# A change to a kernel

A Trainium2 kernel in raw Bass. Each change is traced through the code before it is run; then its result is given, and at the end why.

## The inputs

The reference program's inputs, by name, type and shape:

~~~text
x: float32 [32, 64, 128]
ctx_1024: float32 [32, 64, 128]
mask_BxS2_bf1: bool [32, 64]
L0_xattn_sa_wq: float32 [128, 1024]
L0_xattn_sa_bq: float32 [1024]
L0_xattn_sa_wk: float32 [128, 1024]
L0_xattn_sa_bk: float32 [1024]
L0_xattn_sa_wv: float32 [128, 1024]
L0_xattn_sa_bv: float32 [1024]
L0_xattn_sa_wo: float32 [1024, 128]
L0_xattn_sa_bo: float32 [128]
L0_xattn_ca_wq: float32 [128, 1024]
L0_xattn_ca_bq: float32 [1024]
L0_xattn_ca_wk: float32 [128, 1024]
L0_xattn_ca_bk: float32 [1024]
L0_xattn_ca_wv: float32 [128, 1024]
L0_xattn_ca_bv: float32 [1024]
L0_xattn_ca_wo: float32 [1024, 128]
L0_xattn_ca_bo: float32 [128]
L0_xattn_ffn_w1: float32 [128, 512]
L0_xattn_ffn_b1: float32 [512]
L0_xattn_ffn_w2: float32 [512, 128]
L0_xattn_ffn_b2: float32 [128]
L0_xattn_ln1_g: float32 [128]
L0_xattn_ln1_b: float32 [128]
L0_xattn_ln2_g: float32 [128]
L0_xattn_ln2_b: float32 [128]
L0_xattn_ln3_g: float32 [128]
L0_xattn_ln3_b: float32 [128]
L1_xattn_Wq: float32 [128, 1024]
L1_xattn_Wk: float32 [128, 1024]
L1_xattn_Wv: float32 [128, 1024]
L1_xattn_Wo: float32 [1024, 128]
L1_xattn_ln_gamma: float32 [128]
L1_xattn_ln_beta: float32 [128]
~~~

## The kernel

This version passes the check below. Parts that the changes do not touch are left out, as marked.

~~~python
from contextlib import ExitStack
import numpy as np
import concourse.bass as bass
from concourse import mybir
ALU = mybir.AluOpType
ACT = mybir.ActivationFunctionType
F32 = mybir.dt.float32
F32R = mybir.dt.float32r
BF16 = mybir.dt.bfloat16
AX_X = mybir.AxisListType.X
B, S, E = 32, 64, 128
H, D = 16, 64
PAIRS = H // 2
UNITS = B // 2
CU = 2
CT = CU * 128
LAYERS = 3
N = LAYERS * UNITS
FFN = 512
FC = FFN // 128
HALF = PAIRS // 2
NEG = -1.0e30
BANKS = 4
FIRST, END = -2, N + 2
def projected(u):
    g = u // 2 + 1
    return g if g < N // 2 else None
def ffn_chunk(u):
    g = (u - 5) // 2
    return g if u % 2 and UNITS // 2 <= g < UNITS else None
def attends(u):
    return 0 <= u < N
def turns(u):
    return 0 <= u - 1 < N
def finishes(u):
    return 0 <= u - 2 < N
def rotary(u):
    return projected(u) is not None and projected(u) * 2 // UNITS == 2
def split_heads(u):
    return 2 * UNITS <= u < N
def heads_in_ring(u):
    return finishes(u) and u >= 2 * UNITS
def turned_in(u):
    return projected(u + 1) if u % 2 else projected(u)
def turn_in_step(g):
    return 2 * g - 3 if by_head(2 * g - 2) else 2 * g - 2
def split_in(u):
    g = projected(u + 1)
    return g if u % 2 and g is not None and g * CU < 2 * UNITS else None
def by_head(u):
    return attends(u) and rotary(u)
def defers(u):
    return by_head(u) and u > 2 * UNITS - 1
def masked_by_scalar(u):
    return u % 2 == 1 and 0 < u < 2 * UNITS - 1
def turned_by(u):
    return "AA" if by_head(u) or u >= N - 2 else "DD"
def rest_by_scalar(u):
    return by_head(u) and by_head(u + 1)
def gain_step(f):
    return f + 1 if f >= 2 * UNITS - 3 else f
def gained(u):
    return next((f for f in (u - 1, u) if ffn_chunk(f) is not None and gain_step(f) == u), None)
def fills(u):
    heads = [("O", b, "D" if u >= N and b else "A") for b in range(2)] if heads_in_ring(u) else []
    turn_in = [("T", 0, "AD")] if u % 2 == 0 and UNITS <= 2 * (u // 2 + 1) and projected(u) is not None and not by_head(u) else []
    values = [("V", j, "A") for j in range(2)] if attends(u) else []
    probabilities = [("P", j, turned_by(u)[j]) for j in range(2)] if turns(u) and not defers(u) else []
    deferred = [("PP", j, "A") for j in range(2)] if defers(u - 1) else []
    result = [("Y", 0, "D")] if finishes(u) else []
    project = []
    if projected(u) is not None:
        name = "K" if u % 2 else "Q"
        for j in range(4):
            project.append((name + "r", j, "D") if rotary(u) else (name, j, ("AAAD" if u == FIRST else "ADAD" if u < 0 else "AAAA")[j]))
    next_in = [("T", 0, "AD")] if u % 2 and by_head(u + 1) else []
    if by_head(u):
        ffn = [("FT", 0, "AD")], [("F1", 0, "A"), ("F1", 1, "A")], [("F2", 0, "D")]
        into, inside, outof = ffn if ffn_chunk(u) is not None else ([], [], [])
        if not heads:
            return into + project + result + values + inside + outof + probabilities + next_in
        return deferred + into + project[:2] + heads + project[2:] + values + inside + result + outof + probabilities + next_in
    if ffn_chunk(u) is not None:
        return [("FT", 0, "AD")] + values + probabilities + [("F1", 0, "A"), ("F1", 1, "A")] + project + [("F2", 0, "D")] \
            + result + next_in
    if u == N - 2:
        return deferred + values + heads + probabilities + result
    if u % 2:
        return heads + values + probabilities + project + result
    return deferred + heads + turn_in + values + probabilities + project[:3] + result + project[3:]
class Tally:
    def __init__(self, events):
        self.events = {u: [tuple(e) for e in events(u)] for u in range(FIRST, END)}
    def before(self, u):
        return sum(len(self.events[v]) for v in range(FIRST, u))
    def at(self, u, *event):
        return self.before(u) + self.events[u].index(event) + 1
FILL = Tally(lambda u: [(n, j) for n, j, _ in fills(u)])
EMPTY_A = Tally(lambda u: [(n, j) for n, j, who in fills(u) if "A" in who])
EMPTY_D = Tally(lambda u: [(n, j) for n, j, who in fills(u) if "D" in who])
ALL_FILLS = [(u, n, j, who) for u in range(FIRST, END) for n, j, who in fills(u)]
SCORED = Tally(lambda u: [()] if attends(u) else [])
SHIFTED = Tally(lambda u: [(0,), (1,)] if attends(u) and not by_head(u) else [])
MASKED_BANK = Tally(lambda u: [(0,), (1,)] if masked_by_scalar(u + 1) else [])
EXPED = Tally(lambda u: [(0,), (1,)] if attends(u) else [])
NORMED = Tally(lambda u: ([(0,)] if rest_by_scalar(u) else [(0,), (1,)]) if attends(u) else [])
NORMED_REST = Tally(lambda u: [()] if rest_by_scalar(u) else [])
WEIGHTED = Tally(lambda u: [()] if finishes(u) and not heads_in_ring(u) else [])
HEADED = Tally(lambda u: [(0,), (1,)] if finishes(u) and not heads_in_ring(u) else [])
def by_vector(u):
    return u == END - 1
def vector_steps(u):
    steps = []
    for name, at, *of in vector_order(u):
        if name == "max":
            steps += [("max", at)] + ([("eighth",)] if by_head(u) and not split_heads(u) and at else [])
        elif name == "sum":
            steps += [("sum",), ("recip",)] + ([] if split_heads(u) else [("rinv",)])
        elif name == "fstat":
            steps += [("fstat", 0), ("fstat", 1), ("fmv", 0), ("fmv", 1)]
        elif name in ("fgain", "fout"):
            steps += [(name, 0), (name, 1)]
        elif name == "empty" and fills(of[0] if of else u)[at][0] == "Y":
            y = of[0] if of else u
            steps += [("stat", y), ("mv", y)] + ([("gain",), ("out",)] if by_vector(u) else [])
    return steps
LN_STEPS = ["eps", "rstd", "mr", "scaled", "norm", "gain"]
def residual_steps(u):
    return [("rbias",), ("rbo",), ("res",)] if finishes(u) and u - 2 < 2 * UNITS else []
PSTEP = Tally(lambda u: residual_steps(u)
# ... lines 131 to 133 left out
def rotations(name, j):
    return (0, 1) if (name, j) == ("Kr", 3) else (1,)
ROTATED = Tally(lambda u: [(n, j, v) for n, j, _ in fills(u) if n[1:] == "r" for v in rotations(n, j)])
def stat_step(u):
    return N - 1 if u == N - 2 else u
def vector_order(u):
    emptied = [("empty", at) for at, (_, _, who) in enumerate(fills(u)) if "D" in who]
    if not attends(u):
        weights = [("weights", 0), ("weights", 1)]
        return weights + emptied if u == FIRST else emptied + weights[1:] if u < 0 else emptied
    before = [("norm", j, u - 1) for j in range(1 if rest_by_scalar(u - 1) else 2)] if by_head(u - 1) else []
    maxima = [("max", 0)] + ([] if split_heads(u) else [("max", 1)])
    fgain = [("fgain", 0)] if gained(u) is not None else []
    fout = [("fout", 0)] if ffn_chunk(u - 2) is not None else []
    names = [fills(u)[at][0] for _, at in emptied]
    def those(*wanted):
        return [e for e, n in zip(emptied, names) if n in wanted]
    weights, more_weights = [("weights", 0)], [("weights", 1)]
    ffn = those("F2")
    stat = [("fstat", 0)] if ffn else []
    if by_head(u):
        late, fout = (fout, []) if ffn else ([], fout)
        rotated, end = those("Qr", "Kr"), before + [("sum", 0)] + more_weights + late
        if not split_heads(u):
            return fout + fgain + maxima + those("FT") + rotated + those("Y") + end + ffn + those("T") + stat
        return fout + fgain + maxima + those("FT") + rotated + end + those("Y") + ffn + those("T") + stat
    if u == N - 2:
        return maxima + [("shift", 0), ("shift", 1)] + before + [("sum", 0)]
    if u == N - 1:
        late = [("empty", len(fills(N - 2)) - 1, N - 2)]
        return maxima + [("shift", 0), ("shift", 1)] + late + [("norm", 0, u - 1), ("norm", 1, u - 1), ("sum", 0),
                                                               ("norm", 0, u), ("norm", 1, u)] + those("Y")
    head = maxima + before + those("FT") + ([] if u % 2 else those("T")) + [("shift", 0), ("shift", 1)] + those("P")
    if by_head(u + 1):
        return head + [("sum", 0), ("norm", 0, u)] + weights + [("norm", 1, u)] + fout + ffn + those("Y") + more_weights + those("T") + stat
    if u % 2:
        return head + [("sum", 0), ("norm", 0, u), ("norm", 1, u)] + weights + fout + ffn + stat + fgain + those("Y")
    return head + [("sum", 0), ("norm", 0, u), ("norm", 1, u)] + weights + those("Y")
VSTEP = Tally(vector_steps)
def scalar_order(u):
    emptied = [(at, n, j) for at, (n, j, who) in enumerate(fills(u)) if "A" in who]
    first = ("PP",) if attends(u) and u >= N - 2 else ("PP", "O", "FT", "V")
    ahead = [e for e in emptied if e[1] in first or e[1] == "T" and u % 2 == 0]
    return ahead, [e for e in emptied if e not in ahead]
def build(nc, a, out):
    ctx = ExitStack()
    with ctx:
        def sb(name, shape, dt=F32):
            return ctx.enter_context(nc.sbuf_tensor(name, shape, dt))
        def psum(name):
            return ctx.enter_context(nc.psum_tensor(name, [128, 512], F32))
        def sem(name):
            return ctx.enter_context(nc.semaphore(name))
        X = sb("X", [128, UNITS, E])
# ... lines 188 to 194 left out
        w_lo = [sb(f"w{n}_lo", [128, H * D], F32R) for n in "qkv"]
        wo = sb("wo", [128, 2, PAIRS, E])
        w1_hi = sb("w1_hi", [128, FFN], F32R)
        w1_lo = sb("w1_lo", [128, FFN], F32R)
        w2 = sb("w2", [128, FC, E])
        columns = sb("columns", [128, 6 * PAIRS + FC])
# ... lines 201 to 206 left out
        eye_bf = sb("eye_bf", [128, 128], BF16)
# ... lines 208 to 218 left out
        headsT = sb("headsT", [128, PAIRS, 2, S])
# ... lines 220 to 235 left out
        x2T_lo = sb("x2T_lo", [128, CT], F32R)
        hT = sb("hT", [128, FC, CT])
        w1_raw = hT[:, 0:2, :].rearrange("e c f -> e (c f)")
        fres = sb("fres", [128, 2, E])
        fz = sb("fz", [128, 2, E])
# ... lines 241 to 243 left out
        ps_a = ctx.enter_context(nc.psum_tensor("ps_a", [128, 4, 512], F32))
# ... lines 245 to 283 left out
        def weight(layer, which):
            return a[prefix[layer] + (("w" if layer < 2 else "W") + which)]
        def rows(ap):
            return ap.partition_broadcast(128)
        N_CONST = 2
        EYES, CAUSAL, W1_SPLIT = 4, 7, 9
        MULTIPLIED = 4
        BIAS_STEPS = (1, 5)
        READY = 4
        FIRST_MASKED, FIRST_VALID, MASKED, FOLD = 2, 4, 6, 18
        VALID = {4: (0, slice(4, 10), 8), 5: (0, slice(10, 16), 10), 6: (1, slice(0, 8), 12), 7: (1, slice(8, 16), 14)}
        def parts_ready(layer, n):
            return layer + (2 if n < 2 else 1)
        def new_weights(u, after_input=False):
            if u < 0:
                return {(-2, False): (0, 0), (-2, True): (0, 1), (-1, True): (0, 2)}.get((u, after_input))
            return {(UNITS - 3, False): (1, 0), (UNITS - 2, False): (1, 1),
                    (2 * UNITS - 3, False): (2, 0), (2 * UNITS - 3, True): (2, 1), (2 * UNITS - 1, True): (2, 2)}\
                .get((u, after_input))
        def inputs_of(g):
            layer, place = g * CU // UNITS, g % (UNITS // CU)
            x = (xT_hi[:, g % 2, :, :], xT_lo[:, g % 2, :, :])
            return x, (cT_hi[:, place, :, :], cT_lo[:, place, :, :]) if layer else x
        def by_unit(columns):
            return columns.rearrange("e (u t) -> e u t", u=CU)
        def turned(j):
            a, b = (turn[:, j % 2, k, :].rearrange("d (h t) -> d h t", h=2) for k in range(2))
            return a, b[:, ::-1, :]
        def products(layer):
            return turn[:, layer, :, :].rearrange("d a (p e) -> d (a p) e", e=E)
        def ring(u, at):
            return ps_p[(FILL.before(u) + at) % BANKS]
        def head_bank(u, b):
            return ring(u, head_at(u) + b) if heads_in_ring(u) else ps_a[:, 2 + b, :]
        def head_at(u):
            return [n for n, _, _ in fills(u)].index("O")
        @block.sync
        def _(sp):
            tokens = a["x"].rearrange("(u b) s e -> (b s) u e", b=2)
            turned_x, context = (a[n].rearrange("e (g u t) -> e g u t", u=CU, t=2 * S) for n in ("x_turned", "ctx_turned"))
            first, second = slice(0, H * D // 2), slice(H * D // 2, H * D)
            sp.dma_start(raw[:, 0, :, :], turned_x[:, 0, :, :]).then_inc(raw_loaded[0], 16)
            for n in range(2):
                sp.dma_start(w_raw[n][:, first], weight(0, "qk"[n])[:, first]).then_inc(half_loaded[n], 16)
                sp.dma_start(w_raw[n][:, second], weight(0, "qk"[n])[:, second]).then_inc(w_loaded[n], 16)
            sp.dma_start(columns[:, :], a["columns"]).then_inc(first_loaded, 16)
            for b in range(2):
                sp.dma_start(mask_u8[64 * b:64 * b + 64, :, :, :], a["masks"][b].partition_broadcast(64)).then_inc(mask_loaded, 16)
            sp.dma_start(w_raw[2][:, :], weight(0, "v")).then_inc(w_loaded[2], 16)
            sp.dma_start(raw[:, 1, :, :], turned_x[:, 1, :, :]).then_inc(raw_loaded[1], 16)
            for layer in range(2):
                sp.dma_start(wo[:, layer, :, :], weight(layer, "o").rearrange("(p r) e -> r p e", r=128))\
                  .then_inc(wo_loaded, 16)
            sp.dma_start(raw[:, 2:UNITS // CU, :, :], turned_x[:, 2:UNITS // CU, :, :]).then_inc(raw_loaded[2], 16)
            sp.dma_start(across[:, :, :], rows(a["across"])).then_inc(const_loaded, 16)
            sp.dma_start(X[:, :, :], tokens).then_inc(x_loaded, 16)
            sp.dma_start(rope[:, :, :, :], a["rope"]).then_inc(const_loaded, 16)
            sp.dma_start(w1_raw, a["L0_xattn_ffn_w1"]).then_inc(w1_loaded, 16)
            sp.dma_start(w2[:, :, :], a["L0_xattn_ffn_w2"].rearrange("(c r) e -> r c e", r=128)).then_inc(w2_loaded, 16)
            result = out.rearrange("(u b) s e -> (b s) u e", b=2)
            for u in range(1, END + 1):
                if u in (1, UNITS + 1):
                    layer = u // UNITS
                    for n in range(3):
                        sp.wait_ge(w_ready[n], parts_ready(layer, n))
                        sp.dma_start(w_raw[n][:, :], weight(layer + 1, "qkv"[n])).then_inc(w_loaded[n], 16)
                if u == UNITS + 3:
                    sp.wait_ge(filled, FILL.at(UNITS + 1, "Y", 0))
                    sp.dma_start(wo[:, 0, :, :], weight(2, "o").rearrange("(p r) e -> r p e", r=128)).then_inc(wo_loaded, 16)
                if split_in(u) is not None and split_in(u) < UNITS // CU:
                    g = split_in(u)
                    if u == 1:
                        sp.wait_ge(first_split, 2)
                    sp.wait_ge(inputs_split, 2 * g)
                    of = slice(0 if u == 1 else g, g + 1)
                    sp.dma_start(raw[:, of, :, :], context[:, of, :, :]).then_inc(context_loaded, 16)
                done = u - 3
                if 2 * UNITS <= done < N:
                    if by_vector(u - 1):
                        sp.wait_ge(dve_step, VSTEP.at(u - 1, "out"))
                    else:
                        sp.wait_ge(pool_step, PSTEP.at(u - 1, "out", 0))
                    v = done % 2
                    sp.dma_start(result[:, done % UNITS:done % UNITS + 1, :], y_out[:, v:v + 1, :]).then_inc(stored[v], 16)
            for v in range(2):
                sp.wait_ge(stored[v], 16 * UNITS // 2)
        @block.tensor
        def _(pe):
            mm = nc.tensor.matmul
            def split_product(dst, w, x):
                mm(dst, w[0], x[0], start=True, stop=False)
                mm(dst, w[0], x[1], start=False, stop=False)
                return mm(dst, w[1], x[0], start=False, stop=True)
            def scores(u):
                par, v, layer = u // 2 % 2, u % 2, u // UNITS
                if by_head(u - 1):
                    pe.wait_ge(exped, EXPED.before(u))
                elif SHIFTED.before(u):
                    pe.wait_ge(shifted, SHIFTED.before(u))
                if layer == 2:
                    if u == 2 * UNITS:
                        pe.wait_ge(setup_dve, FOLD)
                        pe.wait_ge(headed, HEADED.before(u))
                    for i in range(4):
                        for b in range(2):
                            of = slice(32 * i, 32 * i + 32)
                            own = (i // 2) ^ b
                            m = mask[of, 1, u % UNITS, own:own + 1, :]
                            mm(ps_a[64 * b:64 * b + 64, i ^ b, 0:256], fold[of, :], m.broadcast_to([32, 4, S]),
                               start=True, stop=False, skip_group_check=True)
                    pe.wait_ge(rotated, ROTATED.at(u - 1 - v, "Kr", 3, v))
                    for quad in range(H // 4):
                        for half in range(2):
                            for i in range(4):
                                for b in range(2):
                                    t = (2 * v + b) * S
                                    of = slice(32 * i, 32 * i + 32)
                                    last = mm(ps_a[64 * b:64 * b + 64, i ^ b, 64 * quad:64 * quad + 64],
                                              qT[of, par, 2 * quad + half, t:t + S], kT[of, par, 2 * quad + half, t:t + S],
                                              start=False, stop=half == 1, skip_group_check=True)
                    last.then_inc(scored, 1)
                    return
                if masked_by_scalar(u):
                    pe.wait_ge(masked, MASKED_BANK.at(u - 1, 1))
                else:
                    for h in range(2):
                        for b in range(2):
                            of = slice(64 * h, 64 * h + 64)
                            m = mask[of, 0 if layer == 0 else 1, u % UNITS, h ^ b:(h ^ b) + 1, :]
                            mm(ps_a[64 * b:64 * b + 64, h ^ b, :], eye_bf[of, of], m.broadcast_to([64, 8, S]),
                               start=True, stop=False, skip_group_check=True)
                if v == 0:
                    out_of_bank(u - 1, "K", 2)
                    out_of_bank(u - 1, "K", 3)
                for p in range(PAIRS):
                    for h in range(2):
                        for b in range(2):
                            t = (2 * v + b) * S
                            of = slice(64 * h, 64 * h + 64)
                            last = mm(ps_a[64 * b:64 * b + 64, h ^ b, 64 * p:64 * p + 64],
                                      qT[of, par, p, t:t + S], kT[of, par, p, t:t + S],
                                      start=False, stop=True, skip_group_check=True)
                last.then_inc(scored, 1)
            def weight_values(u):
                w, last = u - 2, None
                for j in range(2):
                    if defers(u - 1):
                        out_of_bank(u, "PP", j)
                    else:
                        out_of_bank(u - 1, "P", j)
                if heads_in_ring(u):
                    for b in range(2):
                        bank_free(u, head_at(u) + b)
                for p in range(PAIRS):
                    for g in range(2):
                        for b in range(2):
                            c = g ^ b
                            of = slice(64 * g, 64 * g + 64)
                            q = 128 * (p % HALF) + 64 * b
                            before, last = last, mm(head_bank(u, b)[64 * c:64 * c + 64, 64 * p:64 * p + 64],
                                      vv[of, w % 2, c, p, :], probsT[of, p // HALF, q:q + 64],
                                      start=True, stop=True, skip_group_check=True)
                if heads_in_ring(u):
                    before.then_inc(filled, 1)
                    last.then_inc(filled, 1)
                else:
                    last.then_inc(weighted, 1)
            def out_of_bank(u, name, j):
                who = {(n, k): w for n, k, w in fills(u)}[name, j]
                if "A" in who:
                    pe.wait_ge(act_emptied, EMPTY_A.at(u, name, j))
                if "D" in who:
                    pe.wait_ge(dve_emptied, EMPTY_D.at(u, name, j))
            def bank_free(u, at):
                n = FILL.before(u) + at
                if n >= BANKS:
                    was_u, was_name, was_j, who = ALL_FILLS[n - BANKS]
                    if "A" in who:
                        pe.wait_ge(act_emptied, EMPTY_A.at(was_u, was_name, was_j))
                    if "D" in who:
                        pe.wait_ge(dve_emptied, EMPTY_D.at(was_u, was_name, was_j))
            def fill(u, at, name, j):
                bank = ring(u, at)
                bank_free(u, at)
                if name == "T":
                    g = turned_in(u)
# ... lines 470 to 474 left out
                    for k in range(CU):
                        last = nc.tensor.transpose(bank[:, 128 * k:128 * k + 128], X[:, first + k, :], eye[:, :])
                elif name == "V":
                    if j == 0 and u % UNITS == 0:
# ... lines 479 to 483 left out
                    w = [s[:, :].rearrange("e (p h d) -> e p h d", h=2, d=D)[:, :, j, :] for s in (w_hi[2], w_lo[2])]
                    mm(bank[:, :], x[0], w[0], start=True, stop=False)
                    mm(bank[:, :], x[0], w[1], start=False, stop=False)
                    last = mm(bank[:, :], x[1], w[0], start=False, stop=True)
                elif name in ("P", "PP"):
                    unit = u - len(name)
                    if rest_by_scalar(unit) and j == 1:
                        pe.wait_ge(normed_rest, NORMED_REST.at(unit))
                    else:
                        pe.wait_ge(normed, NORMED.at(unit, j))
                    for pp in range(HALF):
                        at_head = 2 * (HALF * j + pp)
                        last = nc.tensor.transpose(bank[:, 128 * pp:128 * pp + 128],
                                                   probs[:, unit % 2, at_head:at_head + 2, :].rearrange("q h k -> q (h k)"),
                                                   eye[:, :])
                elif name[0] in "QK":
                    n_w = "QK".index(name[0])
                    g = projected(u)
                    x = [s[:, :, 0:2 * S] for s in inputs_of(g)[n_w]]
# ... lines 503 to 506 left out
                    elif j == 0:
                        pe.wait_ge(act_emptied, EMPTY_A.at(turn_in_step(g), "T", 0))
                        pe.wait_ge(dve_emptied, EMPTY_D.at(turn_in_step(g), "T", 0))
                    if j == 0:
                        if g * CU % UNITS == 0:
                            pe.wait_ge(w_ready[n_w], parts_ready(g * CU // UNITS, n_w) - (1 if g == 0 else 0))
                    if (j, g) == (2, 0):
                        pe.wait_ge(w_ready[n_w], 2)
                    for k in range(2):
                        of = slice(256 * j + k, 256 * j + 256, 2) if name[1:] == "r" else slice(128 * (2 * j + k), 128 * (2 * j + k) + 128)
                        last = split_product(by_unit(bank[:, CT * k:CT * k + CT]),
                                             [s[:, of] for s in (w_hi[n_w], w_lo[n_w])], x)
                elif name == "Y":
                    if heads_in_ring(u):
                        for b in range(2):
                            out_of_bank(u, "O", b)
                    else:
                        pe.wait_ge(headed, HEADED.at(u, 1))
                    layer = (u - 2) // UNITS
                    if u - 2 in (0, 2 * UNITS):
                        pe.wait_ge(wo_loaded, 32 if layer < 2 else 48)
                    for p in range(PAIRS):
                        last = mm(bank[:, 0:E], headsT[:, p, :, :].rearrange("r b q -> r (b q)"), wo[:, layer % 2, p, :],
                                  start=(p == 0), stop=(p == PAIRS - 1))
                elif name == "FT":
                    pe.wait_ge(pool_step, PSTEP.at(u - 2, "out", 0))
                    for v in range(2):
                        k = (u - 5 + v) % 4
                        last = nc.tensor.transpose(bank[:, 128 * v:128 * v + 128], x2[:, k, :], eye[:, :])
                elif name == "F1":
                    if j == 0:
                        pe.wait_ge(setup_pool, W1_SPLIT)
                        pe.wait_ge(act_emptied, EMPTY_A.at(u, "FT", 0))
                        pe.wait_ge(dve_emptied, EMPTY_D.at(u, "FT", 0))
                    for k in range(2):
                        c = 2 * j + k
                        last = split_product(bank[:, CT * k:CT * k + CT],
                                             [s[:, 128 * c:128 * c + 128] for s in (w1_hi, w1_lo)],
                                             (x2T_hi[:, :], x2T_lo[:, :]))
                else:
                    pe.wait_ge(act_emptied, EMPTY_A.at(u, "F1", 1))
                    pe.wait_ge(w2_loaded, 16)
                    for v in range(2):
                        for c in range(FC):
                            last = mm(bank[:, E * v:E * v + E], hT[:, c, 128 * v:128 * v + 128], w2[:, c, :],
                                      start=(c == 0), stop=(c == FC - 1))
                last.then_inc(filled, 1)
            def bias_of_values(layer):
                pe.wait_ge(multiplied, MULTIPLIED * (layer + 1))
                mm(ps_a[:, 2 + layer, 0:E], valid[:, 2, 0:1].broadcast_to([128, 128]), products(layer)[:, 0, :],
                   start=True, stop=True).then_inc(bvwo_done, 1)
            def keep_clock(n):
                for _ in range(n):
                    mm(ps_a[:, 0, 0:128], eye[:, :], eye[:, :], start=True, stop=True)
            pe.wait_ge(setup_pool, EYES)
            keep_clock(8)
            for u in range(FIRST, END):
                if u in (0, READY):
                    pe.wait_ge(setup_dve, MASKED if u else FIRST_MASKED)
                if attends(u) and u != N - 1:
                    scores(u)
                if u - 1 in BIAS_STEPS:
                    pe.wait_ge(bvwo_read, BIAS_STEPS.index(u - 1) + 1)
                if finishes(u) and not heads_in_ring(u):
                    weight_values(u)
                for at, (name, j, _) in enumerate(fills(u)):
                    if (u, name, j) == (N - 2, "Y", 0):
                        scores(N - 1)
                    if (name, j) == ("O", 0):
                        weight_values(u)
                    elif name != "O":
                        fill(u, at, name, j)
                if u in BIAS_STEPS:
                    bias_of_values(BIAS_STEPS.index(u))
        @block.scalar
        def _(act):
            def empty(u, at, name, j):
                bank = ring(u, at)
                act.wait_ge(filled, FILL.before(u) + at + 1)
                if name == "O":
                    ins = nc.scalar.activation(headsT[:, :, j, :], bank[:, :].rearrange("r (p q) -> r p q", q=S), ACT.Copy)
                elif name == "T":
                    g = turned_in(u)
                    ins = nc.scalar.activation(inputs_of(g)[0][0][:, :, 0:2 * S], by_unit(bank[:, 0:CT]), ACT.Copy)
                elif name == "FT":
                    ins = nc.scalar.activation(x2T_hi[:, :], bank[:, 0:CT], ACT.Copy)
                elif name == "V":
                    if u == N - 2:
                        act.wait_ge(filled, FILL.at(u, "O", 1))
                    ins = nc.scalar.activation(vv[:, u % 2, j, :, :].rearrange("k p d -> k (p d)"), bank[:, :], ACT.Copy)
                elif name in ("P", "PP"):
                    ins = nc.scalar.activation(probsT[:, j, :], bank[:, :], ACT.Copy)
                elif name in ("Q", "K"):
                    g = projected(u)
                    to, bias = (qT, bq) if name == "Q" else (kT, bk)
                    for k in range(2):
                        p = 2 * j + k
                        ins = nc.scalar.activation(to[:, g % 2, p, :], bank[:, CT * k:CT * k + CT], ACT.Identity,
                                                   bias=bias[:, g * CU // UNITS, p:p + 1])
                elif name == "F1":
                    for k in range(2):
                        c = 2 * j + k
                        ins = nc.scalar.activation(hT[:, c, :], bank[:, CT * k:CT * k + CT], ACT.Relu,
                                                   bias=b1[:, c:c + 1])
                ins.then_inc(act_emptied, 1)
            def heads_out(u):
                act.wait_ge(weighted, WEIGHTED.at(u))
                for b in range(2):
                    nc.scalar.activation(headsT[:, :, b, :], head_bank(u, b).rearrange("r (p q) -> r p q", q=S), ACT.Copy)\
                      .then_inc(headed, 1)
            def exponentials(u, j):
                if j == 0 and defers(u - 1):
                    act.wait_ge(filled, FILL.at(u, "PP", 1))
                if by_head(u):
                    act.wait_ge(dve_step, VSTEP.at(u, "max", 0) if split_heads(u) else VSTEP.at(u, "eighth"))
                    for n in range(8 * j, 8 * j + 8):
# ... lines 623 to 625 left out
                        else:
                            scale, bank, k = float(D) ** -0.5, n % 2, n // 2
                            at = PAIRS * bank + k
                        ins = nc.scalar.activation(probs[:, u % 2, n, :], ps_a[:, bank, 64 * k:64 * k + 64], ACT.Exp,
                                                   bias=top[:, at:at + 1], scale=scale)
                    ins.then_inc(exped, 1)
                    return
                act.wait_ge(shifted, SHIFTED.at(u, j))
# ... lines 634 to 639 left out
            def put_masks(u):
                act.wait_ge(setup_dve, FIRST_MASKED if u < READY else MASKED)
                m = mask[:, u // UNITS, u % UNITS, 0:1, :].broadcast_to([128, PAIRS, S])
                for j in range(2):
                    act.wait_ge(shifted, SHIFTED.at(u - 1, j))
                    nc.scalar.activation(ps_a[:, j, :].rearrange("q (p k) -> q p k", k=S), m, ACT.Copy).then_inc(masked, 1)
            def normalise_rest(u):
                act.wait_ge(dve_step, VSTEP.at(u, "recip" if split_heads(u) else "rinv"))
                factor = inv if split_heads(u) else rinv
                for n in range(8, 16):
                    ins = nc.scalar.activation(probs[:, u % 2, n, :], probs[:, u % 2, n, :], ACT.Copy,
                                               scale=factor[:, u % 2, n:n + 1])
                ins.then_inc(normed_rest, 1)
            def split_high(u, after_input=False):
                if new_weights(u, after_input) is None:
                    return
                layer, n = new_weights(u, after_input)
                if layer == 0 and n < 2:
                    act.wait_ge(half_loaded[n], 16)
                    nc.scalar.activation(w_hi[n][:, 0:H * D // 2], w_raw[n][:, 0:H * D // 2], ACT.Copy).then_inc(w_hi_ready[n], 1)
                    act.wait_ge(w_loaded[n], 16)
                    nc.scalar.activation(w_hi[n][:, H * D // 2:H * D], w_raw[n][:, H * D // 2:H * D], ACT.Copy)\
                      .then_inc(w_hi_ready[n], 1)
                    return
                act.wait_ge(w_loaded[n], 16 * (layer + 1))
                if layer:
                    if not after_input:
                        act.wait_ge(filled, FILL.before(u))
                    else:
                        act.wait_ge(filled, FILL.at(u, "K", 3) if n == 1 else FILL.at(u, "V", 1))
                ins = nc.scalar.activation(w_hi[n][:, :], w_raw[n][:, :], ACT.Copy)
                ins.then_inc(w_hi_ready[n], 1)
            for u in range(FIRST, END):
                if u != FIRST:
                    split_high(u)
                if u == 2:
                    act.wait_ge(const_loaded, 16 * N_CONST)
                if by_head(u):
                    if finishes(u) and not heads_in_ring(u):
                        heads_out(u)
                    waiting = list(range(2))
                    for at, (name, j, who) in enumerate(fills(u)):
                        if "A" not in who:
                            continue
                        while waiting and ((name, j) == ("V", 0) or (name, j) == ("O", 0) and len(waiting) == 2):
                            exponentials(u, waiting.pop(0))
                        empty(u, at, name, j)
                        if (name, j) == (("F1", 1) if ffn_chunk(u) is not None else ("V", 1)):
                            split_high(u, after_input=True)
                            if by_head(u - 1):
                                normalise_rest(u - 1)
                    continue
                ahead, behind = scalar_order(u)
                if u == FIRST:
                    act.wait_ge(raw_loaded[0], 16)
                    nc.scalar.activation(xT_hi[:, 0, :, 0:2 * S], raw[:, 0, :, :], ACT.Copy).then_inc(first_split, 1)
                    split_high(u)
                    split_high(u, after_input=True)
                    act.wait_ge(first_loaded, 16)
                if finishes(u) and not heads_in_ring(u):
                    heads_out(u)
                for at, name, j in ahead:
# ... lines 702 to 707 left out
                for at, name, j in behind:
                    empty(u, at, name, j)
                    if (name, j) == ("K", 3) or (name, j, u) == ("K", 2, -1):
                        split_high(u, after_input=True)
                if u in BIAS_STEPS:
                    layer = BIAS_STEPS.index(u)
                    act.wait_ge(bvwo_done, layer + 1)
                    nc.scalar.activation(bvwo[:, layer, :], ps_a[:, 2 + layer, 0:E], ACT.Copy).then_inc(bvwo_read, 1)
        @block.vector
        def _(dve):
            V = nc.vector
            def empty(u, at):
                name, j, _ = fills(u)[at]
                bank = ring(u, at)
                if name[1:] == "r":
                    if j >= 2:
# ... lines 724 to 730 left out
                if name == "T":
                    g = turned_in(u)
                    hi, lo = inputs_of(g)[0]
                    ins = V.tensor_tensor(lo[:, :, 0:2 * S], by_unit(bank[:, 0:CT]), hi[:, :, 0:2 * S].bitcast(F32),
                                          ALU.subtract)
                elif name == "FT":
                    ins = V.tensor_tensor(x2T_lo[:, :], bank[:, 0:CT], x2T_hi[:, :].bitcast(F32), ALU.subtract)
                elif name in ("Q", "K"):
                    g = projected(u)
                    to, bias = (qT, bq) if name == "Q" else (kT, bk)
                    for k in range(2):
                        p = 2 * j + k
                        ins = V.tensor_scalar(to[:, g % 2, p, :], bank[:, CT * k:CT * k + CT],
                                              bias[:, g * CU // UNITS, p:p + 1], None, ALU.add)
                elif name[1:] == "r":
                    ins = V.tensor_tensor(turn[:, j % 2, :, :].rearrange("d a (h b t) -> d a h b t", h=2, t=S),
                                          bank[:, None, :].broadcast_to([128, 2, 512])
                                          .rearrange("d a (h b t) -> d a h b t", h=2, t=S),
                                          rope[:, "QK".index(name[0]), :, None, :].broadcast_to([128, 4, 4, S])
                                          .rearrange("d (a h) b t -> d a h b t", a=2), ALU.mult)
                elif name == "P":
                    ins = V.tensor_copy(probsT[:, j, :], bank[:, :])
                elif name == "O":
                    ins = V.tensor_copy(headsT[:, :, j, :], bank[:, :].rearrange("r (p q) -> r p q", q=S))
                elif name == "F2":
                    if ffn_chunk(u - 2) is not None:
                        dve.wait_ge(dve_step, VSTEP.at(u, "fout", 1))
                    dve.wait_ge(pool_step, PSTEP.at(u, "fres"))
                    ins = V.tensor_tensor(fz[:, :, :], bank[:, 0:2 * E].rearrange("t (v e) -> t v e", v=2),
                                          fres[:, :, :], ALU.add)
                elif name == "Y":
                    add, unit = res[:, None, :], (u - 2) % UNITS
                    if residual_steps(u):
                        dve.wait_ge(pool_step, PSTEP.at(u, "res"))
                    else:
                        dve.wait_ge(pool_step, PSTEP.at(u - 2, "out", 0))
                        add = X[:, unit:unit + 1, :]
                    ins = V.tensor_tensor(z[:, u % 2:u % 2 + 1, :], bank[:, None, 0:E], add, ALU.add)
                ins.then_inc(dve_emptied, 1)
                if name == "Y":
                    dve.wait_ge(dve_emptied, EMPTY_D.at(u, "Y", 0))
# ... lines 772 to 784 left out
            def ffn_stats(u):
                dve.wait_ge(dve_emptied, EMPTY_D.at(u, "F2", 0))
                for v in range(2):
                    V.bn_stats(fstat[:, v, :], fz[:, v, :]).then_inc(dve_step, 1)
                for v in range(2):
                    dve.wait_ge(dve_step, VSTEP.at(u, "fstat", v))
                    V.bn_aggr(fmv[:, v, :], fstat[:, v, :]).then_inc(dve_step, 1)
            def ffn_gain(u):
                for v in range(2):
                    dve.wait_ge(dve_step, VSTEP.at(gained(u), "fmv", v))
                    V.scalar_tensor_tensor(fz[:, v, :], fz[:, v, :], fmv[:, v, 0:1], gain[:, 2, :],
                                           ALU.subtract, ALU.mult).then_inc(dve_step, 1)
            def ffn_out(u):
                f = u - 2
                dve.wait_ge(pool_step, PSTEP.at(f, "frstd"))
                for v in range(2):
                    dve.wait_ge(dve_step, VSTEP.at(gain_step(f), "fgain", v))
                    V.scalar_tensor_tensor(X[:, (f - 5 + v) % UNITS, :], fz[:, v, :], frstd[:, v:v + 1], shift_[:, 2, :],
                                           ALU.mult, ALU.add).then_inc(dve_step, 1)
            def score_heads(u, j):
                if split_heads(u):
                    return ps_a[:, 2 * j:2 * j + 2, 0:256].rearrange("q m (f k) -> q m f k", k=S)
                return ps_a[:, j, :].rearrange("q (p k) -> q p k", k=S)
            def maximum(u, j):
                dve.wait_ge(scored, SCORED.at(u))
                if split_heads(u):
                    V.tensor_reduce(top[:, :].rearrange("q (m f) -> q m f", m=4),
                                    ps_a[:, :, 0:256].rearrange("q m (f k) -> q m f k", k=S), AX_X, ALU.max,
                                    negate=by_head(u)).then_inc(dve_step, 1)
                else:
                    V.tensor_reduce(top[:, PAIRS * j:PAIRS * j + PAIRS], score_heads(u, j), AX_X, ALU.max)\
                     .then_inc(dve_step, 1)
                    if by_head(u) and j == 1:
                        dve.wait_ge(dve_step, VSTEP.at(u, "max", 1))
                        V.tensor_scalar(top[:, :], top[:, :], -float(D) ** -0.5, None, ALU.mult).then_inc(dve_step, 1)
# ... lines 820 to 834 left out
            def sums(u):
                beside_exponentials(u)
                dve.wait_ge(exped, EXPED.at(u, 1))
                V.tensor_reduce(total[:, :], probs[:, u % 2, :, :], AX_X, ALU.add).then_inc(dve_step, 1)
                dve.wait_ge(dve_step, VSTEP.at(u, "sum"))
                V.reciprocal(inv[:, u % 2, :], total[:, :]).then_inc(dve_step, 1)
                if split_heads(u):
                    return
                dve.wait_ge(dve_step, VSTEP.at(u, "recip"))
                unit = u % UNITS
                V.tensor_scalar(rinv[:, u % 2, :], inv[:, u % 2, :], valid[:, u // UNITS, unit:unit + 1], None, ALU.mult)\
                 .then_inc(dve_step, 1)
            def normalise(u, j):
                if j == 0:
                    dve.wait_ge(dve_step, VSTEP.at(u, "recip" if split_heads(u) else "rinv"))
                p = probs[:, u % 2, 8 * j:8 * j + 8, :]
                factor = inv if split_heads(u) else rinv
                V.tensor_tensor(p, p, factor[:, u % 2, 8 * j:8 * j + 8, None].broadcast_to([128, 8, S]), ALU.mult)\
                 .then_inc(normed, 1)
# ... lines 854 to 867 left out
            def masks(units):
                V.tensor_scalar(mask[:, 1, units, :, :], mask_u8[:, units, :, :], -NEG, NEG, ALU.mult, ALU.add)\
                 .then_inc(setup_dve, 1)
            def causal_masks(units, ready):
                dve.wait_ge(setup_dve, ready)
                n = units.stop - units.start
                V.tensor_tensor(mask[:, 0, units, :, :].rearrange("q u b k -> q (u b) k"),
                                mask[:, 1, units, :, :].rearrange("q u b k -> q (u b) k"),
                                causal[:, None, :].broadcast_to([128, 2 * n, S]), ALU.min).then_inc(setup_dve, 1)
            def keys_at_all(kind, units, masked, count):
                dve.wait_ge(setup_dve, masked)
                V.tensor_reduce(valid[:, kind, units], mask[:, kind, units, 0, :], AX_X, ALU.max).then_inc(setup_dve, 1)
                dve.wait_ge(setup_dve, count - 1)
                V.tensor_scalar(valid[:, kind, units], valid[:, kind, units], NEG / 2, None, ALU.is_gt).then_inc(setup_dve, 1)
                dve.wait_ge(setup_dve, count)
            def beside_exponentials(u):
# ... lines 884 to 892 left out
                elif u == 8:
                    for i in range(4):
                        of = slice(32 * i, 32 * i + 32)
                        V.tensor_copy(fold[of, :].rearrange("r (two c) -> r two c", two=2),
                                      eye_bf[of, None, of].broadcast_to([32, 2, 32])).then_inc(setup_dve, 1)
            def before_m1():
                dve.wait_ge(mask_loaded, 32)
                dve.wait_ge(setup_pool, CAUSAL)
                masks(slice(0, READY))
                causal_masks(slice(0, READY), FIRST_MASKED - 1)
# ... lines 903 to 932 left out
        def _(pool):
            G = nc.gpsimd
            def chain(u, *event):
                pool.wait_ge(pool_step, PSTEP.at(u, *event))
            def settled(u, *event):
                if PSTEP.at(u, *event) > 1:
                    pool.wait_ge(pool_step, PSTEP.at(u, *event) - 1)
            def repeat(g):
                for part in inputs_of(g)[1]:
                    last = G.tensor_copy(part[:, :, 2 * S:3 * S], part[:, :, 0:S].bitcast(F32))
                last.then_inc(repeated, 1)
            def split_inputs(u):
                g = split_in(u)
# ... lines 946 to 960 left out
            def rotate(u, groups):
                for j in groups:
                    name, to = ("Kr", kT) if u % 2 else ("Qr", qT)
                    pool.wait_ge(dve_emptied, EMPTY_D.at(u, name, j))
                    parts = rotations(name, j)
                    for v in parts:
                        of = slice(128 * v, 128 * v + 128) if len(parts) == 2 else slice(0, CT)
                        G.tensor_tensor(to[:, projected(u) % 2, 2 * j:2 * j + 2, of], *[t[:, :, of] for t in turned(j)],
                                        ALU.add).then_inc(rotated, 1)
# ... lines 970 to 982 left out
            def bias_products(layer):
                pool.wait_ge(first_loaded, 16)
                pool.wait_ge(wo_loaded, 32)
                t, done = products(layer), MULTIPLIED * layer
                G.tensor_tensor(t, wo[:, layer, :, :], bv[:, layer, :, None].broadcast_to([128, PAIRS, E]), ALU.mult)\
                 .then_inc(multiplied, 1)
                for k, n in enumerate((4, 2, 1)):
                    pool.wait_ge(multiplied, done + k + 1)
                    G.tensor_tensor(t[:, 0:n, :], t[:, 0:n, :], t[:, n:2 * n, :], ALU.add).then_inc(multiplied, 1)
            def split_values():
                pool.wait_ge(filled, FILL.at(UNITS - 1, "V", 1))
                pool.wait_ge(w_loaded[2], 32)
                G.tensor_copy(w_hi[2][:, :], w_raw[2][:, :]).then_inc(w_hi_ready[2], 1)
                pool.wait_ge(w_hi_ready[2], parts_ready(1, 2))
                G.tensor_tensor(w_lo[2][:, :], w_raw[2][:, :], w_hi[2][:, :].bitcast(F32), ALU.subtract).then_inc(w_ready[2], 1)
# ... lines 998 to 1047 left out
            def before_2():
                pool.wait_ge(w1_loaded, 16)
                G.tensor_copy(w1_hi[:, :], w1_raw).then_inc(setup_pool, 1)
                pool.wait_ge(setup_pool, W1_SPLIT - 1)
                G.tensor_tensor(w1_lo[:, :], w1_raw, w1_hi[:, :].bitcast(F32), ALU.subtract).then_inc(setup_pool, 1)
                pool.wait_ge(const_loaded, 16 * N_CONST)
                pool.wait_ge(x_loaded, 16)
                pool.wait_ge(bvwo_read, 1)
            G.memset(eye[:, :], 0.0).then_inc(setup_pool, 1)
            G.memset(eye_bf[:, :], 0.0).then_inc(setup_pool, 1)
            pool.wait_ge(setup_pool, 2)
            for t in (eye, eye_bf):
# ... lines 1060 to 1077 left out
_INS = ['x', 'ctx_1024', 'mask_BxS2_bf1',
# ... lines 1079 to 1084 left out
def rotary_tables():
    inv_freq = (1.0 / 10000.0 ** (np.arange(0, D, 2, dtype=np.float32) / np.float32(D))).astype(np.float32)
    angle = np.arange(S, dtype=np.float32)[None, :] * np.tile(inv_freq, 4)[:, None]
    cos, sin = np.cos(angle).astype(np.float32), np.sin(angle).astype(np.float32)
    keys = np.stack([cos, cos, sin, -sin], axis=1)
    return np.ascontiguousarray(np.stack([keys * np.float32(D ** -0.5), keys], axis=1))
def kernel(**inputs):
# ... lines 1092 to 1107 left out
    aps = {name: nc.dram_tensor("in_" + name, v.shape, mybir.dt.from_np(v.dtype), kind="ExternalInput").ap()
           for name, v in arrays.items()}
    out = nc.dram_tensor("out_0", (B, S, E), F32, kind="ExternalOutput").ap()
# ... lines 1111 to 1114 left out
~~~

## The check

Each version is built for the chip and then run in the instruction-level simulator with its race detector on. The run must end, and the outputs must be finite and agree with the reference within bounds. A version can fail by a data race, a semaphore race, a deadlock, NaN or inf, wrong values, a read of memory that it has not written, or a refusal by the build. The simulator fills memory that was never written with NaN and refuses most reads of bytes that still belong to an earlier tile. The race detector takes semaphore waits and drains, with what follows from them, as order. Queue order serves between TensorE's matmuls and transposes, except in the row-tile case below; on another engine it does not order a compute instruction's write after an earlier compute instruction's read, whatever the distance. It also counts as data races, when nothing orders them, two engines on one PSUM bank and 32-partition quadrant, reads included; two matmuls from different row tiles of one tiling mode into one bank and quadrant; and two Pool instructions in which different Q7 cores both read or both write the same 16 partitions, the cores being counted from each operand's start partition. A wait on an engine's compute instruction covers its earlier compute instructions. Most reads of SBUF or PSUM bytes last written under another tensor's name are refused, padding included.

## Change 1, to the kernel above

~~~diff
--- before.py
+++ after.py
@@ -62,7 +62,7 @@
 def gained(u):
     return next((f for f in (u - 1, u) if ffn_chunk(f) is not None and gain_step(f) == u), None)
 def fills(u):
-    heads = [("O", b, "D" if u >= N and b else "A") for b in range(2)] if heads_in_ring(u) else []
+    heads = [("O", b, "D" if u >= N and b else "A") for b in range(2)] if heads_in_ring(u) and u < END - 1 else []
     turn_in = [("T", 0, "AD")] if u % 2 == 0 and UNITS <= 2 * (u // 2 + 1) and projected(u) is not None and not by_head(u) else []
     values = [("V", j, "A") for j in range(2)] if attends(u) else []
     probabilities = [("P", j, turned_by(u)[j]) for j in range(2)] if turns(u) and not defers(u) else []
@@ -85,6 +85,8 @@
             + result + next_in
     if u == N - 2:
         return deferred + values + heads + probabilities + result
+    if u == END - 2:
+        return heads + probabilities + [("OO", b, "AD"[b]) for b in range(2)] + result
     if u % 2:
         return heads + values + probabilities + project + result
     return deferred + heads + turn_in + values + probabilities + project[:3] + result + project[3:]
@@ -108,7 +110,7 @@
 WEIGHTED = Tally(lambda u: [()] if finishes(u) and not heads_in_ring(u) else [])
 HEADED = Tally(lambda u: [(0,), (1,)] if finishes(u) and not heads_in_ring(u) else [])
 def by_vector(u):
-    return u == END - 1
+    return u >= END - 2
 def vector_steps(u):
     steps = []
     for name, at, *of in vector_order(u):
@@ -314,9 +316,15 @@
         def ring(u, at):
             return ps_p[(FILL.before(u) + at) % BANKS]
         def head_bank(u, b):
-            return ring(u, head_at(u) + b) if heads_in_ring(u) else ps_a[:, 2 + b, :]
+            return ring(head_step(u), head_at(u) + b) if heads_in_ring(u) else ps_a[:, 2 + b, :]
+        def head_step(u):
+            return END - 2 if u == END - 1 else u
+        def head_name(u):
+            return "OO" if u == END - 1 else "O"
         def head_at(u):
-            return [n for n, _, _ in fills(u)].index("O")
+            return [n for n, _, _ in fills(head_step(u))].index(head_name(u))
+        def heads_of(u):
+            return hT[:, :, :].rearrange("r c (two b q) -> r (c two) b q", two=2, b=2) if u == END - 1 else headsT
         @block.sync
         def _(sp):
             tokens = a["x"].rearrange("(u b) s e -> (b s) u e", b=2)
@@ -374,6 +382,10 @@
                 mm(dst, w[0], x[0], start=True, stop=False)
                 mm(dst, w[0], x[1], start=False, stop=False)
                 return mm(dst, w[1], x[0], start=False, stop=True)
+            def fill_wait(n):
+                for k in range(n):
+                    of = slice(64 * (k % 2), 64 * (k % 2) + 64)
+                    mm(ps_a[of, 3, 0:8], eye_bf[of, of], eye_bf[of, 0:8], start=True, stop=True, skip_group_check=True)
             def scores(u):
                 par, v, layer = u // 2 % 2, u % 2, u // UNITS
                 if by_head(u - 1):
@@ -412,6 +424,8 @@
                             m = mask[of, 0 if layer == 0 else 1, u % UNITS, h ^ b:(h ^ b) + 1, :]
                             mm(ps_a[64 * b:64 * b + 64, h ^ b, :], eye_bf[of, of], m.broadcast_to([64, 8, S]),
                                start=True, stop=False, skip_group_check=True)
+                if u == 0:
+                    fill_wait(64)
                 if v == 0:
                     out_of_bank(u - 1, "K", 2)
                     out_of_bank(u - 1, "K", 3)
@@ -433,7 +447,7 @@
                         out_of_bank(u - 1, "P", j)
                 if heads_in_ring(u):
                     for b in range(2):
-                        bank_free(u, head_at(u) + b)
+                        bank_free(head_step(u), head_at(u) + b)
                 for p in range(PAIRS):
                     for g in range(2):
                         for b in range(2):
@@ -519,14 +533,16 @@
                 elif name == "Y":
                     if heads_in_ring(u):
                         for b in range(2):
-                            out_of_bank(u, "O", b)
+                            out_of_bank(head_step(u), head_name(u), b)
                     else:
                         pe.wait_ge(headed, HEADED.at(u, 1))
                     layer = (u - 2) // UNITS
                     if u - 2 in (0, 2 * UNITS):
                         pe.wait_ge(wo_loaded, 32 if layer < 2 else 48)
                     for p in range(PAIRS):
-                        last = mm(bank[:, 0:E], headsT[:, p, :, :].rearrange("r b q -> r (b q)"), wo[:, layer % 2, p, :],
+                        if (u, p) == (END - 2, HALF):
+                            weight_values(END - 1)
+                        last = mm(bank[:, 0:E], heads_of(u)[:, p, :, :].rearrange("r b q -> r (b q)"), wo[:, layer % 2, p, :],
                                   start=(p == 0), stop=(p == PAIRS - 1))
                 elif name == "FT":
                     pe.wait_ge(pool_step, PSTEP.at(u - 2, "out", 0))
@@ -574,7 +590,7 @@
                         scores(N - 1)
                     if (name, j) == ("O", 0):
                         weight_values(u)
-                    elif name != "O":
+                    elif name not in ("O", "OO"):
                         fill(u, at, name, j)
                 if u in BIAS_STEPS:
                     bias_of_values(BIAS_STEPS.index(u))
@@ -583,8 +599,9 @@
             def empty(u, at, name, j):
                 bank = ring(u, at)
                 act.wait_ge(filled, FILL.before(u) + at + 1)
-                if name == "O":
-                    ins = nc.scalar.activation(headsT[:, :, j, :], bank[:, :].rearrange("r (p q) -> r p q", q=S), ACT.Copy)
+                if name in ("O", "OO"):
+                    ins = nc.scalar.activation(heads_of(u + len(name) - 1)[:, :, j, :],
+                                               bank[:, :].rearrange("r (p q) -> r p q", q=S), ACT.Copy)
                 elif name == "T":
                     g = turned_in(u)
                     ins = nc.scalar.activation(inputs_of(g)[0][0][:, :, 0:2 * S], by_unit(bank[:, 0:CT]), ACT.Copy)
@@ -750,8 +767,8 @@
                                           .rearrange("d (a h) b t -> d a h b t", a=2), ALU.mult)
                 elif name == "P":
                     ins = V.tensor_copy(probsT[:, j, :], bank[:, :])
-                elif name == "O":
-                    ins = V.tensor_copy(headsT[:, :, j, :], bank[:, :].rearrange("r (p q) -> r p q", q=S))
+                elif name in ("O", "OO"):
+                    ins = V.tensor_copy(heads_of(u + len(name) - 1)[:, :, j, :], bank[:, :].rearrange("r (p q) -> r p q", q=S))
                 elif name == "F2":
                     if ffn_chunk(u - 2) is not None:
                         dve.wait_ge(dve_step, VSTEP.at(u, "fout", 1))
~~~

### Trace

1. Hunks, with N = 48 and END = 50.
- `heads` is dropped for u = 49.
- `fills(48)` gains `OO` 0 and 1, which shifts FILL, EMPTY_A, EMPTY_D and ALL_FILLS.
- `by_vector` also holds at 48: VSTEP, the store wait, and callers that are left out.
- New helpers `head_step`, `head_name`, `heads_of`; the last is a view of `hT`.
- `fill_wait`: bf16 matmuls into `ps_a[of, 3, 0:8]`.
- `fill_wait(64)` is called inside `scores(0)`.
- `bank_free` in `weight_values` goes through `head_step`.
- Y waits on `head_name`, calls `weight_values(49)` at p = 4 of step 48, and reads `heads_of(u)`.
- The PE loop skips `OO`.
- ScalarE and VectorE `empty` handle `OO`.

2. New lists. `projected(47)` is None, so `by_head(47)` and `defers(47)` are false. With F = `FILL.before(48)`, the table gives each fill and its `filled` count.
- O0 (A): position F, count F+1. O1 (D): F+1, count F+2.
- P0 (A): F+2, count F+3. P1 (A): F+3, count F+4.
- OO0 (A): F+4, count F+5, the bank of O0. OO1 (D): F+5, count F+6, the bank of O1.
- Y48 (D): F+6, count F+7, the bank of P0.
- `fills(49)` is `[Y]`, because `turns(49)` is false: position F+7, the bank of P1.
Steps below 48 keep their lists, so all earlier counts stand.

3. Does `filled` still rise in list order? PE at 48 runs `weight_values(48)` (F+1, F+2), then P0 and P1 (F+3, F+4). It skips both `OO` entries and enters Y. Y issues p = 0..3 with no increment, then `weight_values(49)` adds F+5 and F+6, then p = 4..7 end with F+7. The variable `last` in `weight_values` is local, so Y's increment rides on its own p = 7 matmul. Increments and positions agree, and step 49 adds F+8.

4. Do the emptying counts match? `scalar_order(48)` has `first = ("PP","O","FT","V")`, so ahead is O0 and behind is P0, P1, OO0, which is EMPTY_A's order. `vector_order(48)` returns `emptied`: O1, OO1, Y, which is EMPTY_D's order. `"OO"[1:]` is "O", so the rotary branch is not taken. The VectorE wait on `filled` lies in lines left out.

5. Can the waits form a cycle? Y48 waits in `bank_free(48, 6)` for P0 emptied, which needs count F+3, already issued. It waits for O0 and O1 emptied, which need F+1 and F+2. `weight_values(49)` takes `out_of_bank(48, "P", j)`, which needs F+4, and `bank_free(48, 4 + b)`, which resolves to ALL_FILLS[F+b], that is O0 and O1. Y49 waits in `bank_free(49, 0)` for P1, and in `out_of_bank(48, "OO", b)` for counts F+5 and F+6. Every wait points at an increment PE issued earlier, so no cycle forms.

6. Does the interruption damage Y48's accumulation? The Trainium skill, "PSUM — Partial Sum Buffer", states that a starting matmul clears written-bits only in the bank holding its output. Y48 sits at ring position F+6; the inserted `start=True` matmuls write F+4 and F+5. These are three different residues modulo 4, so p = 4..7 still add onto p = 0..3. The inserted matmuls carry `skip_group_check=True`.

7. Inputs of `weight_values(49)`, where w = 47. `probsT` holds unit 47 once P0 and P1 are emptied, and both are waited for. Those ScalarE writes wait for F+3 and F+4, which come after the reads of `probsT` by `weight_values(48)`. `vv[:, 1]` was written by ScalarE at step 47, earlier than P of step 48, so the `act_emptied` wait covers it. The inputs are the same values as before the change.

8. PSUM sharing at the end. ScalarE reads bank F+4 and VectorE reads F+5 while PE finishes Y in F+6, each on its own bank. The row-tiled writes into F+4 and F+5 follow those of `weight_values(48)` through the emptied semaphores, which in turn waited on `filled`. That is semaphore order and not queue order alone.

9. The view of `hT`. The shape [128, 4, 256] with `two=2, b=2` gives q = 64 and [128, 8, 2, 64], the shape and fp32 type of `headsT`. Slice `[:, p, :, :]` is 128 contiguous elements. `heads_of(u + len(name) - 1)` gives `headsT` for "O" and `hT` for "OO" at 48. ScalarE writes b = 0 and VectorE writes b = 1, which are disjoint bytes that together cover everything Y49 reads, under the name `hT`. The last earlier reader is F2 at u = 35 on PE, covered by a wait on a later `filled` count. Pool's reads of `w1_raw` precede `pe.wait_ge(setup_pool, W1_SPLIT)`. Y48's p = 4..7 keep reading `headsT`, which nothing overwrites any more.

10. `fill_wait`: is it a row-tile conflict? Even k uses rows 0–63 into partitions 0–63, and odd k uses rows 64–127 into partitions 64–127. The bank is shared but the quadrants are not, so the rule as stated is not met. The operands are bf16 in SBUF with an fp32 PSUM output, and `eye_bf` is ready through `pe.wait_ge(setup_pool, EYES)`. The mask groups open in banks 0 and 1 are untouched by a start in bank 3. Earlier writers of `ps_a` (`keep_clock`, the masks) use banks 0 and 1, and the printed readers at step 0 read those two only.

11. The next 64-by-64 writer of bank 3 is `weight_values(2)` with b = 1 and `c = g ^ 1`. It sends row tile 1 into partitions 0–63, where `fill_wait` used row tile 0, so this pair needs semaphore order. `out_of_bank(1, "P", j)` waits on `dve_emptied`, which follows the `filled` increment of step 1's transposes. Those are PE instructions later than `fill_wait`, and a wait on them covers earlier ones. The pair is ordered, and `start=True` overwrites the dummy columns before `heads_out` reads them.

12. `by_vector(48)`. `vector_steps(48)` gains `gain` and `out`, and the store at u = 49 (done = 46, `y_out[:, 0]`) waits on `VSTEP.at(48, "out")`, which exists. The printed users of a Pool `out` step are Y48 (step 46), Y49 (step 47) and FT (up to 33), so none asks for step 48. At step 47 `by_vector` is false, so the late Y46 is unaffected. The `stored` totals remain 8 stores of 16 each. The VectorE norm, the PSTEP tail and `layer_norm` are left out, including whatever orders the write of `y_out[:, 0]` after the store of done = 44.

13. Weighing. Counts, bank reuse, the interrupted group and the `hT` view all close on printed lines, apart from VectorE's left-out wait on `filled`, and no certain fault was found. The riskiest printed new access is `fill_wait` in bank 3 against the crossed row tiles of `weight_values(2)`, closed by `out_of_bank(u - 1, "P", j)`. Next is the `OO` refill of the O banks, closed by `bank_free(head_step(u), head_at(u) + b)`. The remaining doubt is a data race in the unprinted norm now run by VectorE at step 48. The version is expected to pass.

Verdict before the run: it passes the check (chance of passing: 70 in 100).

### Result

The version passed the check. It also gave the right result on a Trainium2 chip.

## Why change 1 passed

A near version failed with a data race:

~~~text
PsumBankConflict: PSUM bank conflict (core 0): PE WRITE(ps_a) and the earlier PE WRITE(ps_a) both use PSUM bank 3, partitions 64-95, and nothing orders them: the earlier instruction is PE instruction #261 and engine PE is only synchronized with PE instructions through #225. PSUM collision: two Tensor Engine matmuls from different row tiles (stationary operands at SBUF partitions 64 and 0, tiling mode 64x64) write the same PSUM bank quadrant (partitions 64-127 and 64-127) without ordering. The PE array runs different row tiles of one tiling mode concurrently; on trn2 this is NRT error 1004 (PSUM_COLLISION) at 4 or more fp32 columns per matmul and silently wrong sums at 1-2 columns.
[cut]
~~~

From that version to this one:

~~~diff
--- before.py
+++ after.py
@@ -425,6 +425,6 @@
                             mm(ps_a[64 * b:64 * b + 64, h ^ b, :], eye_bf[of, of], m.broadcast_to([64, 8, S]),
                                start=True, stop=False, skip_group_check=True)
-                if u in (0, 2):
-                    fill_wait(32)
+                if u == 0:
+                    fill_wait(64)
                 if v == 0:
                     out_of_bank(u - 1, "K", 2)
~~~

The riskiest place is `fill_wait` in bank 3 of `ps_a`, which `weight_values` also writes for b = 1. The rule, from the message and the Trainium skill's "PSUM — Partial Sum Buffer": two row tiles of one tiling mode writing one bank and quadrant need ordering, here semaphore order. Odd k sends rows 64–127 into partitions 64–127; `weight_values(2)` with g = 0, b = 1, c = 1 sends rows 0–63 there.

With `if u == 0:` the dummies precede step 1. Before `weight_values(2)`, `pe.wait_ge(bvwo_read, BIAS_STEPS.index(u - 1) + 1)` follows ScalarE's wait on `bvwo_done`, raised by `bias_of_values(0)` at the end of step 1, which covers them.

The near version's `if u in (0, 2):` put 32 of them inside `scores(2)`, after every PE instruction those waits cover. The likely pair is k = 31 and that `weight_values(2)` matmul: stationary partitions 64 and 0. The ids fit: 261 − 225 = 36, four mask matmuls plus 32 dummies after the bias matmul. Each dummy writes 8 columns, over the message's threshold of 4; harm on the chip is not run.

The vendor sentence quoted in that skill text bars different row tiles from a whole bank, wider than the message's quadrant. `fill_wait` and `scores` share banks across quadrants, and the chip result was right.

The trace in hindsight. No step's conclusion is false, but step 12's list of the printed users of a Pool `out` step is incomplete: it leaves out Y34 to Y47 and the store's `PSTEP.at(u - 1, "out", 0)`, which ask for step 47 at most. Step 11 decided it: it paired `fill_wait` with `weight_values(2)` in bank 3 and asked for semaphore order. It traced partitions 0–63; the message concerns the mirror pair at 64–127, which the same order covers. Its closure through `dve_emptied` rested on VectorE's left-out wait on `filled`; the printed `bvwo_done` and `bvwo_read` chain closes it without that. Steps 4 and 8 leaned on the same unseen wait. Step 12's doubt about the left-out norm at step 48 and the reuse of `y_out[:, 0]` is settled for the check: no race was reported.

To carry over. When filler matmuls with a row-tiled operand are added into a PSUM bank that looks spare, find the next matmul of the same tiling mode into that bank and quadrant from another row tile, and check that a semaphore waited on before it stems from a PE matmul or transpose no earlier than the last filler, or that an explicit drain of PE lies between them. Repeat this for every step at which the filler is called.
